# A change to a kernel

A Trainium2 kernel in raw Bass. Each change is traced through the code before it is run; then its result is given, and at the end why.

## The inputs

From the reference program:

~~~python
kernel_name = 'mk_seq_preln_d4_jaxref_r8_82fd76'
~~~

The reference program's inputs, by name, type and shape:

~~~text
L0_attn_x: float32 [2, 1024, 256]
L0_attn_Wq: float32 [256, 256]
L0_attn_bq: float32 [256]
L0_attn_Wk: float32 [256, 256]
L0_attn_bk: float32 [256]
L0_attn_Wv: float32 [256, 256]
L0_attn_bv: float32 [256]
L0_attn_Wo: float32 [256, 256]
L0_attn_bo: float32 [256]
L0_ffn_in_gamma: float32 [256]
L0_ffn_in_beta: float32 [256]
L0_ffn_agg_w: float32 [256, 256]
L0_ffn_agg_b: float32 [256]
L0_ffn_pn_gamma: float32 [256]
L0_ffn_pn_beta: float32 [256]
L0_ffn_d1_w: float32 [256, 1024]
L0_ffn_d1_b: float32 [1024]
L0_ffn_d2_w: float32 [1024, 256]
L0_ffn_d2_b: float32 [256]
L0_ffn_bc_w: float32 [256, 256]
L0_ffn_bc_b: float32 [256]
L0_ffn_gate_w: float32 [256, 256]
L0_ffn_gate_b: float32 [256]
L0_ffn_out_gamma: float32 [256]
L0_ffn_out_beta: float32 [256]
L1_attn_Wq: bfloat16 [4, 256, 256]
L1_attn_bq: bfloat16 [4, 256]
L1_attn_Wk: bfloat16 [4, 256, 256]
L1_attn_bk: bfloat16 [4, 256]
L1_attn_Wv: bfloat16 [4, 256, 256]
L1_attn_bv: bfloat16 [4, 256]
L1_attn_Wo: bfloat16 [4, 256, 256]
L1_attn_bo: bfloat16 [4, 256]
L1_ffn_w_norm: float32 [256]
L1_ffn_w_router: float32 [256, 32]
L1_ffn_w_gate: float32 [32, 256, 176]
L1_ffn_w_up: float32 [32, 256, 176]
L1_ffn_w_down: float32 [32, 176, 256]
L1_ffn_sw_gate: float32 [256, 704]
L1_ffn_sw_up: float32 [256, 704]
L1_ffn_sw_down: float32 [704, 256]
L1_ffn_w_shared_gate: float32 [256, 1]
L2_attn_ln_w: float32 [256]
L2_attn_ln_b: float32 [256]
L2_attn_in_proj_w: float32 [1288, 256]
L2_attn_dt_bias: float32 [8]
L2_attn_A_log: float32 [8]
L2_attn_Dp: float32 [8]
L2_attn_norm_w: float32 [512]
L2_attn_out_proj_w: float32 [256, 512]
L2_attn_fc1_w: float32 [1024, 256]
L2_attn_fc1_b: float32 [1024]
L2_attn_fc2_w: float32 [256, 1024]
L2_attn_fc2_b: float32 [256]
L2_ffn_gate_w: float32 [8, 256]
L2_ffn_expert_gate: float32 [8, 176, 256]
L2_ffn_expert_up: float32 [8, 176, 256]
L2_ffn_expert_down: float32 [8, 256, 176]
L2_ffn_shared_gate: float32 [352, 256]
L2_ffn_shared_up: float32 [352, 256]
L2_ffn_shared_down: float32 [256, 352]
L3_attn_w_qkvz: float32 [8192, 256]
L3_attn_w_ba: float32 [64, 256]
L3_attn_conv_w: float32 [6144, 1, 4]
L3_attn_A_log: float32 [32]
L3_attn_dt_bias: float32 [32]
L3_attn_norm_weight: float32 [64]
L3_attn_w_out: float32 [256, 2048]
L3_ffn_w_gate_up: float32 [2048, 256]
L3_ffn_w_proj: float32 [256, 1024]
~~~

## The kernel

This version passes the check below. Parts that the changes do not touch are left out, as marked.

~~~python
import numpy as np
from contextlib import ExitStack
import concourse.bass as bass
from concourse import mybir
FIRST_STAGE, LAST_STAGE = 0, 7
F32 = mybir.dt.float32
BF16 = mybir.dt.bfloat16
I32 = mybir.dt.int32
U32 = mybir.dt.uint32
ALU = mybir.AluOpType
ACT = mybir.ActivationFunctionType
AX = mybir.AxisListType
P = 128
B, S, H = 2, 1024, 256
T = B * S
NT = T // P
KC = H // P
BANK = 512
# ... lines 19 to 21 left out
        sb = lambda name, shape, dt=F32: es.enter_context(nc.sbuf_tensor(name, shape, dt))
        self.x = sb("x_resid", [P, NT, H])
        self.h = sb("h_norm", [P, NT, H])
        self.hT = sb("h_normT", [P, KC, T])
        self.ident = sb("ident", [P, P])
        self.ones = sb("ones", [P, P])
        self.eps = sb("eps", [P, 4])
        self.ps = es.enter_context(nc.psum_tensor("ps", [P, 8, BANK], F32))
class Phase:
    def __init__(self, core, tag):
        self.core, self.nc, self.tag, self.es, self.sems = core, core.nc, tag, ExitStack(), []
# ... lines 33 to 35 left out
    def __exit__(self, *a):
        done = self.es.__exit__(*a)
# ... lines 38 to 41 left out
    def sb(self, name, shape, dt=F32):
        return self.es.enter_context(self.nc.sbuf_tensor(f"{self.tag}_{name}", shape, dt))
    def sem(self, name):
        self.sems.append(self.nc.alloc_semaphore(f"{self.tag}_{name}"))
        return self.sems[-1]
# ... lines 47 to 52 left out
        block = ph.block()
        @block.sync
        def _(sp):
            sp.dma_start(core.x[:], core.dram["x"]).then_inc(loaded, 16)
            sp.wait_ge(loaded, 16)
        @block.gpsimd
        def _(pool):
            pool.memset(core.ident[:], 0.0).then_inc(filled, 1)
            pool.memset(core.ones[:], 1.0)
            for i, v in enumerate((1e-5, 1e-6, float(np.finfo(np.float32).eps), 1.0)):
                pool.memset(core.eps[:, i:i + 1], v)
            pool.wait_ge(filled, 1)
            pool.affine_select(out=core.ident[:], in_=core.ident[:], compare_op=ALU.not_equal, fill=1.0,
                               base=0, pattern=[[-1, P]], channel_multiplier=1).then_inc(shaped, 1)
            pool.wait_ge(shaped, 1)
# ... lines 68 to 71 left out
        block = ph.block()
        @block.sync
        def _(sp):
            sp.dma_start(core.dram["out"], core.x[:]).then_inc(stored, 16)
            sp.wait_ge(stored, 16)
def layer_norm(core, tag):
    nc = core.nc
    with Phase(core, tag) as ph:
# ... lines 80 to 84 left out
        h_ready, turned, copied = ph.sem("h"), ph.sem("turned"), ph.sem("copied")
        block = ph.block()
# ... lines 87 to 100 left out
        def _(act):
            act.wait_ge(mv_ready, NT)
            act.activation(std[:], mv[:, :, 1], ACT.Sqrt, bias=core.eps[:, 0:1]).then_inc(std_ready, 1)
            for u in range(NT // 2):
                act.wait_ge(turned, u + 1)
                act.activation(core.hT[:, :, u * 2 * P:(u + 1) * 2 * P],
                               core.ps[:, u % 4, :].rearrange("p (k n) -> p k n", k=KC), ACT.Copy).then_inc(copied, 1)
        @block.tensor
        def _(pe):
            for u in range(NT // 2):
                if u >= 4:
                    pe.wait_ge(copied, u - 3)
                pe.wait_ge(h_ready, 2 * u + 2)
                for k in range(KC):
                    for j in range(2):
                        c = k * 2 * P + j * P
                        last = pe.transpose(core.ps[:, u % 4, c:c + P], core.h[:, 2 * u + j, k * P:(k + 1) * P],
                                            core.ident[:])
                last.then_inc(turned, 1)
# ... lines 120 to 123 left out
NQ = S // P
def attention0(core):
    nc, ps, hT, dram = core.nc, core.ps, core.hT, core.dram
    with Phase(core, "a0") as ph:
        wqk = ph.sb("wqk", [P, HF0, KC, 4, P])
        wv, bv = ph.sb("wv", [P, KC, H]), ph.sb("bv", [P, H])
        bqk, par = ph.sb("bqk", [P, HF0, 4]), ph.sb("par", [P, PA0])
# ... lines 131 to 142 left out
        prob = ph.sb("prob", [P, 3, 2, BANK])
# ... lines 144 to 153 left out
        block = ph.block()
# ... lines 155 to 166 left out
        NW, NR = len(windows), len(rounds)
        done = [2 * n + 2 for n in range(NR)]
        end_of = {w: max(n for n, (ww, _) in enumerate(rounds) if ww == w) for w in range(NW)}
        @block.sync
        def _(sp):
            sp.dma_start(wqk[:, 0], dram["a0_wqk"][:, 0]).then_inc(wload0, 16)
            for dst, name in ((bqk, "a0_bqk"), (cos, "a0_cos"), (sin, "a0_sin"), (par, "a0_par")):
                sp.dma_start(dst[:], dram[name]).then_inc(const, 16)
            sp.dma_start(wqk[:, 1], dram["a0_wqk"][:, 1]).then_inc(wload1, 16)
            sp.dma_start(wv[:], dram["a0_wv"]).then_inc(wvload, 16)
            for dst, name in ((bv, "a0_bv"), (strip, "a0_strip"), (pick, "a0_pick"), (wo, "a0_wo")):
                sp.dma_start(dst[:], dram[name]).then_inc(const2, 16)
# ... lines 179 to 202 left out
        def _(pe):
# ... lines 204 to 263 left out
            def score(n):
                w, kt = rounds[n]
# ... lines 266 to 285 left out
            def values(n):
                w, kt = rounds[n]
# ... lines 288 to 324 left out
        def _(act):
# ... lines 326 to 341 left out
            for n, (w, kt) in enumerate(rounds):
                c0 = first_col(w, kt)
                for g in range(2):
# ... lines 345 to 348 left out
                    act.activation(prob[:, u % 3, :, c0:BANK], ps[:, 2 * (u % 3):2 * (u % 3) + 2, c0:BANK], ACT.Exp,
                                   scale=1.0 / float(np.sqrt(D0))).then_inc(probs, 1)
# ... lines 351 to 407 left out
def layout_attention0(a):
    swap = np.arange(H).reshape(-1, 2)[:, ::-1].reshape(-1)
    wqk = np.zeros((P, HF0, KC, 4, P), np.float32)
    bqk = np.zeros((P, HF0, 4), np.float32)
# ... lines 412 to 414 left out
    for f in range(HF0):
        rows = slice(f * P, (f + 1) * P)
        for c, (w, bias) in enumerate((("Wq", "bq"), ("Wk", "bk"))):
            w, bias = a["L0_attn_" + w], a["L0_attn_" + bias]
# ... lines 419 to 437 left out
class Chain:
    def __init__(self, eng, sem, base=0):
        self.eng, self.sem, self.base, self.n = eng, sem, base, 0
    def link(self, ins):
        self.n += 1
        ins.then_inc(self.sem, 1)
        self.eng.wait_ge(self.sem, self.base + self.n)
# ... lines 445 to 447 left out
def thought0(core):
    nc, ps, hT, dram = core.nc, core.ps, core.hT, core.dram
    with Phase(core, "f0") as ph:
# ... lines 451 to 464 left out
        (load, g_done, gated, summed, squared, var_sum, std_ready, t_ready, lin, a_ready, gelu, dlin, rep_ready, bc_done,
         bc_ready, dve_own, pool_own, o_ready, stat, aggr, so_ready, norm, load_first, sig, biased) = (ph.sem(n) for n in (
             "load", "g_done", "gated", "summed", "squared", "var_sum", "std", "t", "lin", "a", "gelu", "dlin", "rep", "bc_done",
             "bc", "dve", "pool", "o", "stat", "aggr", "so", "norm", "load_first", "sig", "biased"))
        block = ph.block()
        HALF = NT // B
# ... lines 471 to 473 left out
        both = lambda v: v.unsqueeze(2).broadcast_to([P, v.shape[1], B])
        over = lambda v: v.unsqueeze(1).broadcast_to([P, KC, B])
        @block.sync
        def _(sp):
            for dst, name in ((cols, "f0_cols"), (agg, "f0_agg"), (gate_w, "f0_gate_w")):
                sp.dma_start(dst[:], dram[name]).then_inc(load_first, 16)
            for dst, name in ((d1, "f0_d1"), (d2, "f0_d2"), (bc, "f0_bc"), (bc_b, "f0_bc_b"), (gate_b, "f0_row_gate_b"), (out_g, "f0_row_g"), (out_b, "f0_row_b")):
                src = dram[name]
                if name.startswith("f0_row"):
                    src = src.broadcast_to([P, H])
                sp.dma_start(dst[:], src).then_inc(load, 16)
        @block.tensor
        def _(pe):
# ... lines 487 to 504 left out
            moments(0, hT[:, :, S - 1:T:S])
# ... lines 506 to 538 left out
        def _(act):
            def gate_copy(s, j):
                act.wait_ge(g_done, 4 * s + j + 1)
                act.activation(gate[:, bass.ds(4 * s + j, 1), :].rearrange("p o n -> p (o n)"), ps[:, j, 0:H],
                               ACT.Copy).then_inc(gated, 1)
            act.wait_ge(var_sum, 1)
            act.activation(std[:], VAR, ACT.Sqrt, bias=core.eps[:, 1:2], scale=1.0 / H).then_inc(std_ready, 1)
            with act.Fori(0, STEPS0) as s:
                act.wait_ge(var_sum, s + 2)
                act.activation(std[:], VAR, ACT.Sqrt, bias=core.eps[:, 1:2], scale=1.0 / H).then_inc(std_ready, 1)
# ... lines 549 to 554 left out
            for c in range(4):
                if c == 1:
                    act.wait_ge(bc_done, 1)
                    act.activation(bcast[:], chain.rearrange("p (b n) -> p b n", b=B), ACT.Copy).then_inc(bc_ready, 1)
                act.wait_ge(biased, 4 * c + 4)
                act.activation(gate[:, 4 * c:4 * c + 4, :], gate[:, 4 * c:4 * c + 4, :], ACT.Sigmoid).then_inc(sig, 1)
            for b in range(B):
                act.wait_ge(aggr, (b + 1) * HALF)
                act.activation(so[:, b * HALF:(b + 1) * HALF], mv[:, b * HALF:(b + 1) * HALF, 1], ACT.Sqrt,
                               bias=core.eps[:, 1:2]).then_inc(so_ready, 1)
        @block.vector
        def _(dve):
# ... lines 567 to 577 left out
            own = Chain(dve, dve_own)
            norm_t(own, 0, hT[:, :, S - 1:T:S], in_g, in_b)
            dve.wait_ge(dlin, 1)
            dve.tensor_tensor(th[:], LIN[:, 0:KC, :], both(agg_b), ALU.add).then_inc(a_ready, 1)
            assert own.n == 5
            with dve.Fori(0, STEPS0) as s:
                own = Chain(dve, dve_own, 5 + 6 * s)
# ... lines 585 to 591 left out
                assert own.n == 6
            dve.wait_ge(a_ready, 2 * STEPS0 + 1)
            for b in range(B):
                for k in range(KC):
                    last = dve.tensor_copy(rep[:, k, b, :], th[:, k, b:b + 1].broadcast_to([P, P]))
            last.then_inc(rep_ready, 1)
            own = Chain(dve, dve_own, 5 + 6 * STEPS0)
# ... lines 599 to 607 left out
            def moments_own(b):
                for n in range(b * HALF, (b + 1) * HALF):
                    i = n - b * HALF
                    if i < ON_POOL:
                        dve.wait_ge(o_ready, b * ON_POOL + i + 1)
# ... lines 613 to 636 left out
        def _(pool):
# ... lines 638 to 644 left out
            own = Chain(pool, pool_own)
            for b in range(B):
                for n in range(b * HALF, b * HALF + ON_POOL):
                    pool.wait_ge(sig, n // 4 + 1)
                    own.link(pool.tensor_tensor(o[:, n, :], gate[:, n, :], bcast[:, b, :], ALU.mult))
                    pool.tensor_tensor(o[:, n, :], o[:, n, :], core.h[:, n, :], ALU.add).then_inc(o_ready, 1)
def k_major(w):
    return w.reshape(w.shape[0] // P, P, w.shape[1]).transpose(1, 0, 2)
def as_cols(v):
    return v.reshape(-1, P).T
def layout_thought0(a):
    g = lambda n: a["L0_ffn_" + n]
    cols = np.zeros((P, 16 + MC0), np.float32)
    for i, n in enumerate(("in_gamma", "in_beta", "pn_gamma", "pn_beta", "agg_b", "d2_b")):
        cols[:, 2 * i:2 * i + 2] = as_cols(g(n))
    cols[:, 16:] = as_cols(g("d1_b"))
    return {"f0_agg": k_major(g("agg_w")), "f0_bc": k_major(g("bc_w")), "f0_gate_w": k_major(g("gate_w")),
            "f0_d1": k_major(g("d1_w")), "f0_d2": k_major(g("d2_w")), "f0_cols": cols,
            "f0_bc_b": g("bc_b")[None], "f0_row_gate_b": g("gate_b")[None], "f0_row_g": g("out_gamma")[None],
            "f0_row_b": g("out_beta")[None]}
LAYERS1 = 4
QB = BANK // P
# ... lines 667 to 744 stand in the diff
                        for half in range(2):
                            i = 2 * r + half
                            if r >= 1:
# ... lines 748 to 767 stand in the diff
                for j in range(2):
                    t = 2 * u + j
                    for m in range(KC):
                        last = pe.transpose(ps[:, u % 4, j * H + m * P:j * H + (m + 1) * P], hT[:, m, t * P:(t + 1) * P],
                                            core.ident[:])
# ... lines 773 to 816 stand in the diff
                        dve.wait_ge(turned, 2 * NT * l + 2 * r + half + 1)
                        if blk >= 2:
# ... lines 819 to 830 stand in the diff
                    own.link(dve.reciprocal(rinv[:, n % 2:n % 2 + 1], rs[:, n % 2:n % 2 + 1]))
# ... lines 832 to 849 stand in the diff
E1, TOP1, F1, CAP1 = 32, 4, 176, 128
FS1 = 704
FH1 = F1 // 2
SM = [P] * (FS1 // P) + [FS1 % P]
SC = len(SM)
EG = 4
DROPPED = float(1 << 20)
def experts1(core):
    nc = core.nc
    with Phase(core, "m1") as outer:
        wv = outer.sb("wv", [P, TOP1, NT])
        gidx = outer.sb("gidx", [P, TOP1, NT], I32)
        rows_in = nc.dram_tensor("m1_rows_in", [E1 * CAP1, H], F32).ap()
        rows_out = nc.dram_tensor("m1_rows_out", [E1 * CAP1, H], F32).ap()
# ... lines 864 to 869 left out
def shared_rows(pe, core, blocks, sgu, sd, hid, gu, hid_ready, down, x_added):
    ps, hT = core.ps, core.hT
    for b, tb in enumerate(blocks):
# ... lines 873 to 882 left out
        for j in range(4):
            if b >= 1 and j % 2 == 0:
                pe.wait_ge(x_added, 4 * b + j - 2)
# ... lines 886 to 897 left out
def route1(core, rows_in, wv, gidx, sgu, sd, sgate, wgu, wd):
    nc, ps, hT, dram, x1 = core.nc, core.ps, core.hT, core.dram, core.h
    with Phase(core, "r1") as ph:
        wn, wr = ph.sb("wn", [P, H]), ph.sb("wr", [P, KC, E1 + 1])
        before, base = ph.sb("before", [P, P]), ph.sb("base", [P, E1])
# ... lines 903 to 908 left out
        prob, left = ph.sb("prob", [P, NT, pad]), ph.sb("left", [P, NT, pad])
        top = ph.sb("top", [P, NT, 8])
# ... lines 911 to 916 left out
        (load, zeroed, zero_put, consts, x_h, ss_ready, std_ready, x1_ready, turned, hT_ready, logit, ex_in, ex_ready,
         own_dve, mask_ready, counted, routed, scattered, gu, silu_ready, hid_ready, down, x_added, sg_ready, groups) = (
            ph.sem(n) for n in ("load", "zeroed", "zero_put", "consts", "x_h", "ss", "std", "x1", "turned", "hT", "logit", "ex_in",
                                "ex", "own_dve", "mask", "counted", "routed", "scattered", "gu", "silu", "hid", "down",
                                "x_added", "sg", "groups"))
        block = ph.block()
        NTB = T // BANK
        HALF = NT // 2
# ... lines 925 to 927 left out
        def _(sp):
            sp.dma_start(wn[:], dram["m1_wn"].broadcast_to([P, H])).then_inc(load, 16)
# ... lines 930 to 940 left out
        def _(pool):
            pool.memset(zero[:], 0.0).then_inc(zeroed, 1)
            pool.memset(before[:], 1.0).then_inc(consts, 1)
            pool.memset(prob[:], 2.0).then_inc(consts, 1)
# ... lines 945 to 955 left out
            for r in range(TOP1):
                pool.wait_ge(routed, r + 1)
                for t in range(NT):
                    pool.indirect_dma_start(out=rows_in, out_offset=bass.IndirectOffsetOnAxis(ap=sidx[:, r, t:t + 1], axis=0),
# ... lines 960 to 963 left out
        def _(act):
# ... lines 965 to 967 left out
            act.activation(std[:], ss[:], ACT.Sqrt, bias=core.eps[:, 1:2], scale=1.0 / H).then_inc(std_ready, 1)
            for u in range(NT // 2):
                act.wait_ge(turned, u + 1)
                act.activation(hT[:, :, u * 2 * P:(u + 1) * 2 * P], ps[:, u % 4, :].rearrange("p (k n) -> p k n", k=KC),
                               ACT.Copy).then_inc(hT_ready, 1)
# ... lines 973 to 976 left out
            act.activation(ex[:], ex[:], ACT.Exp).then_inc(ex_ready, 1)
            shared_silu(act, core, silu, gu, hid_ready, silu_ready)
        @block.tensor
        def _(pe):
            for u in range(NT // 2):
# ... lines 982 to 984 left out
                for k in range(KC):
                    for j in range(2):
                        c = k * 2 * P + j * P
                        last = pe.transpose(ps[:, u % 4, c:c + P], x1[:, 2 * u + j, k * P:(k + 1) * P], core.ident[:])
                last.then_inc(turned, 1)
# ... lines 990 to 1002 left out
            shared_rows(pe, core, range(NTB // 2), sgu, sd, hid, gu, hid_ready, down, x_added)
        @block.vector
        def _(dve):
            own = Chain(dve, own_dve)
# ... lines 1007 to 1034 left out
            dve.tensor_tensor(mask[:], left[:, :, 0:E1], prob[:, :, 0:E1], ALU.not_equal).then_inc(mask_ready, 1)
# ... lines 1036 to 1067 left out
            for tb in range(NTB // 2):
# ... lines 1069 to 1073 left out
                for j in range(4):
                    t = 4 * tb + j
                    dve.wait_ge(down, t // 2 + 1)
                    dve.scalar_tensor_tensor(out=core.x[:, t, :], in0=ps[:, 6 + j // 2, (j % 2) * H:(j % 2 + 1) * H],
                                             scalar=sgate[:, t:t + 1], in1=core.x[:, t, :], op0=ALU.mult,
                                             op1=ALU.add).then_inc(x_added, 1)
def expert_rows1(core, rows_in, rows_out, wgu, wd):
    nc, ps, dram = core.nc, core.ps, core.dram
    with Phase(core, "e1") as ph:
# ... lines 1083 to 1087 left out
        turned, xT_ready, gu, silu_ready, hid_ready, down, y_ready = (
            ph.sem(n) for n in ("turned", "xT", "gu", "silu", "hid", "down", "y"))
        block = ph.block()
# ... lines 1091 to 1166 left out
def combine1(core, rows_out, wv, gidx, sgu, sd, sgate):
    nc, ps = core.nc, core.ps
    RING = 8
    with Phase(core, "c1") as ph:
        row = ph.sb("row", [P, RING, H])
        silu, hid = ph.sb("silu", [P, 3, BANK]), ph.sb("hid", [P, 2, SC, BANK])
        fetched = [ph.sem(f"fetched{i}") for i in range(RING)]
        added, gu, silu_ready, hid_ready, down, x_added = (ph.sem(n) for n in ("added", "gu", "silu", "hid", "down", "x_added"))
        block = ph.block()
# ... lines 1176 to 1178 left out
        def _(pool):
            for n in range(NT * TOP1):
                t, r = n // TOP1, n % TOP1
                if n >= RING:
                    pool.wait_ge(added, n - RING + 1)
                pool.indirect_dma_start(out=row[:, n % RING, :], out_offset=None, in_=rows_out,
                                        in_offset=bass.IndirectOffsetOnAxis(ap=gidx[:, r, t:t + 1], axis=0),
                                        bounds_check=E1 * CAP1 - 1, oob_is_err=False).then_inc(fetched[n % RING], 16)
        @block.tensor
        def _(pe):
            shared_rows(pe, core, blocks, sgu, sd, hid, gu, hid_ready, down, x_added)
        @block.scalar
        def _(act):
            shared_silu(act, core, silu, gu, hid_ready, silu_ready)
# ... lines 1193 to 1243 left out
def affine_norm2(core):
    nc, ps, dram, h = core.nc, core.ps, core.dram, core.h
    with Phase(core, "n2") as ph:
# ... lines 1247 to 1249 left out
        load, stat, aggr, std_ready, own_dve, x_h, centred, scaled, h_ready, turned, copied = (
            ph.sem(n) for n in ("load", "stat", "aggr", "std", "own_dve", "x_h", "centred", "scaled", "h", "turned", "copied"))
        block = ph.block()
        @block.sync
        def _(sp):
            sp.dma_start(w[:], dram["s2_ln_w"].broadcast_to([P, H])).then_inc(load, 16)
            sp.dma_start(b[:], dram["s2_ln_b"].broadcast_to([P, H])).then_inc(load, 16)
        @block.gpsimd
        def _(pool):
            for t in range(NT):
                pool.tensor_tensor(core.x[:, t, :], core.x[:, t, :], h[:, t, :], ALU.add).then_inc(x_h, 1)
# ... lines 1261 to 1283 left out
        def _(act):
            act.wait_ge(aggr, NT)
            act.activation(std[:], mv[:, :, 1], ACT.Sqrt, bias=core.eps[:, 0:1]).then_inc(std_ready, 1)
            for u in range(NT // 2):
                act.wait_ge(turned, u + 1)
                act.activation(core.hT[:, :, u * 2 * P:(u + 1) * 2 * P],
                               ps[:, u % 4, :].rearrange("p (k n) -> p k n", k=KC), ACT.Copy).then_inc(copied, 1)
        @block.tensor
        def _(pe):
            for u in range(NT // 2):
                if u >= 4:
                    pe.wait_ge(copied, u - 3)
                pe.wait_ge(h_ready, 2 * u + 2)
                for k in range(KC):
                    for j in range(2):
                        c = k * 2 * P + j * P
                        last = pe.transpose(ps[:, u % 4, c:c + P], h[:, 2 * u + j, k * P:(k + 1) * P], core.ident[:])
                last.then_inc(turned, 1)
def scan2(core, y):
    nc, ps, hT, dram = core.nc, core.ps, core.hT, core.dram
# ... lines 1304 to 1312 left out
        upto, after = ph.sb("upto", [P, P]), ph.sb("after", [P, P])
# ... lines 1314 to 1328 left out
        block = ph.block()
# ... lines 1330 to 1333 left out
        def _(sp):
            for dst, name in ((wtok, "s2_wtok"), (dtb, "s2_dtb")):
                sp.dma_start(dst[:], dram[name]).then_inc(load_tok, 16)
            for dst, name in ((wbc, "s2_wbc"), (wz, "s2_wz")):
                sp.dma_start(dst[:], dram[name]).then_inc(load, 16)
            for dst, name, n in ((na, "s2_alog", NH2), (dp, "s2_dp", NH2), (nw, "s2_nw", DI2)):
                sp.dma_start(dst[:], dram[name].broadcast_to([P, n])).then_inc(load, 16)
# ... lines 1341 to 1573 left out
def mlp2(core, y):
    nc, ps, hT, dram = core.nc, core.ps, core.hT, core.dram
    NTB = T // BANK
    with Phase(core, "p2") as ph:
# ... lines 1578 to 1580 left out
        load_up, load, up, act_r, out_p, x_added = (ph.sem(n) for n in ("load_up", "load", "up", "act", "out", "x"))
        block = ph.block()
        @block.sync
        def _(sp):
            for dst, name in ((f1, "s2_f1"), (b1, "s2_b1")):
                sp.dma_start(dst[:], dram[name]).then_inc(load_up, 16)
            for dst, name in ((f2, "s2_f2"), (op, "s2_op"), (b2, "s2_b2")):
                sp.dma_start(dst[:], dram[name]).then_inc(load, 16)
# ... lines 1589 to 1615 left out
        def _(act):
            act.wait_ge(load_up, 16 * 2)
            for n in range(NTB * MC2):
                tb, m = n // MC2, n % MC2
                act.wait_ge(up, n + 1)
                if tb >= 2:
                    act.wait_ge(out_p, 4 * (tb - 1))
                act.activation(hid[:, tb % 2, m, :], ps[:, n % 4, :], ACT.Gelu_apprx_tanh, bias=b1[:, m:m + 1]).then_inc(act_r, 1)
        @block.vector
        def _(dve):
            for t in range(NT):
                dve.wait_ge(out_p, t + 1)
                dve.tensor_tensor(core.x[:, t, :], ps[:, 4 + t % 4, 0:H], core.x[:, t, :], ALU.add).then_inc(x_added, 1)
# ... lines 1629 to 1649 left out
def experts2(core):
    nc, ps, hT, dram = core.nc, core.ps, core.hT, core.dram
    NTB = T // BANK
    with Phase(core, "e2") as ph:
# ... lines 1654 to 1658 left out
        ex, prob, left = ph.sb("ex", [P, NT, E2]), ph.sb("prob", [P, NT, pad]), ph.sb("left", [P, NT, pad])
        top, w = ph.sb("top", [P, NT, 8]), ph.sb("w", [P, NT, P])
# ... lines 1661 to 1663 left out
        (load_r, load, const, logit, ex_in, ex_r, own_dve, w_r, turned, wT_r, gu, silu_r, wsp, hid_r, down, x_added) = (
            ph.sem(n) for n in ("load_r", "load", "const", "logit", "ex_in", "ex", "own_dve", "w", "turned", "wT", "gu", "silu", "wsp",
                                "hid", "down", "x"))
        block = ph.block()
        each = lambda v: v.unsqueeze(2).broadcast_to([P, NT, E2])
        @block.sync
        def _(sp):
            sp.dma_start(wr[:], dram["e2_wr"]).then_inc(load_r, 16)
            for dst, name in ((wgu, "e2_wgu"), (spread32, "e2_spread"), (wd, "e2_wd")):
                sp.dma_start(dst[:], dram[name]).then_inc(load, 16)
        @block.gpsimd
        def _(pool):
            pool.memset(prob[:], 2.0).then_inc(const, 1)
            pool.memset(w[:], 0.0).then_inc(const, 1)
            pool.wait_ge(const, 2)
            pool.memset(w[:, :, 0:1], 1.0).then_inc(const, 1)
            pool.wait_ge(load, 16 * 3)
            pool.tensor_copy(spread[:], spread32[:]).then_inc(const, 1)
# ... lines 1682 to 1812 left out
HALF = CH3
# ... lines 1814 to 1833 left out
    nc, ps, hT, dram = core.nc, core.ps, core.hT, core.dram
# ... lines 1835 to 1837 left out
        load, zp, zd, bap, beta_r, va_r, own, mag_r, ln_r, na_r, gl_r, sums, e_r = (
            ph.sem(n) for n in ("load", "zp", "zd", "bap", "beta", "va", "own", "mag", "ln", "na", "gl", "sums", "e"))
        block = ph.block()
# ... lines 1841 to 1850 left out
        def _(sp):
            sp.dma_start(ct[:], dram["d3_const"]).then_inc(load, 16)
            sp.dma_start(wba[:], dram["d3_wba"]).then_inc(load, 16)
            sp.dma_start(dtb[:], dram["d3_dtb"]).then_inc(load, 16)
            for h in range(2):
                sp.dma_start(na[64 * h:64 * h + 64], dram["d3_alog"][h:h + 1].broadcast_to([64, PAIRS3])).then_inc(load, 16)
# ... lines 1857 to 1923 left out
def heads3(core, ct, beta, gl, eg, egr, gcs):
    nc, ps, hT, dram = core.nc, core.ps, core.hT, core.dram
    with Phase(core, "h3") as ph:
# ... lines 1927 to 1936 left out
        gm, dec, xT, mT, wc, u_, pT, st = (compact(n) for n in ("gm", "dec", "xT", "mT", "wc", "u", "pT", "st"))
# ... lines 1938 to 1959 left out
        block = ph.block()
# ... lines 1961 to 1971 left out
        half = lambda g: slice(BANK * g, BANK * (g + 1))
# ... lines 1973 to 1979 left out
        turned = lambda n: ps[:, n:n + 2, :].rearrange("p a (j n) -> p a j n", n=HALF)
# ... lines 1981 to 2040 left out
        def _(pool):
# ... lines 2042 to 2052 left out
            def solve(f):
# ... lines 2054 to 2059 left out
                for k in range(DB3 - 1):
                    below, left = DB3 - 1 - k, k + 1
                    column = grid(nd)[:, k + 1:DB3, k:k + 1].broadcast_to([P, below, left])
                    row = xb[:, k * DB3:k * DB3 + left].unsqueeze(1).broadcast_to([P, below, left])
# ... lines 2064 to 2575 left out
        def _(dve):
            LINKS = 3
# ... lines 2578 to 2754 left out
NQ3 = 4
WQ3 = W3 // NQ3
class Quantize3:
    LINKS = 10
    def __init__(self, core, ph):
        self.core = core
# ... lines 2761 to 2763 left out
        self.scale = ph.sb("t3_scale", [P, WQ3 // GRP3], BF16)
        self.loaded, self.cast, self.own, self.ready = (ph.sem(f"t3_{n}") for n in ("loaded", "cast", "own", "ready"))
        self.kept = ph.sem("t3_kept")
        core.t3_q = core.nc.dram_tensor("t3_q", [P, W3], BF16).ap()
# ... lines 2768 to 2781 left out
        raw, w, hi, lo, mean, scale, thr = self.raw, self.w, self.hi, self.lo, self.mean, self.scale, self.thr
# ... lines 2783 to 2809 left out
    nc, ps = core.nc, core.ps
# ... lines 2811 to 2816 left out
        idb, turned, copied, split = (ph.sem(n) for n in ("idb", "turned", "copied", "split"))
        block = ph.block()
# ... lines 2819 to 2821 left out
        def _(sp):
            for i, load in enumerate(loads):
                piece = slice(i * W3 // PIECES, (i + 1) * W3 // PIECES)
                sp.dma_start(hi[:, piece], core.t3_q[:, piece]).then_inc(load, 16)
        @block.gpsimd
        def _(pool):
            pool.tensor_copy(identb[:], core.ident[:]).then_inc(idb, 1)
        @block.vector
        def _(dve):
            c = Chain(dve, split)
            rest = core.h[:].rearrange("p t n -> p (t n)").rearrange("p (k t) -> p k t", k=KC)
            value = core.hT[:]
            for n in range(PARTS3):
                c.link(dve.tensor_copy(hp[:, n], value))
                if n < PARTS3 - 1:
                    c.link(dve.tensor_tensor(rest, value, hp[:, n], ALU.subtract))
                value = rest
        @block.tensor
        def _(pe):
            pe.wait_ge(idb, 1)
            NU = len(turns) // 4
            for u in range(NU):
                if u % (NU // PIECES) == 0:
                    pe.wait_ge(loads[u // (NU // PIECES)], 16)
                if u >= 4:
                    pe.wait_ge(copied, u - 3)
                for j in range(4):
                    kind, i, k = turns[4 * u + j]
                    o = i * H + k * P if kind == 0 else NG + i * HID3 + k * P
                    last = pe.transpose(psb[:, u % 4, j * P:(j + 1) * P], hi[:, o:o + P], identb[:])
                last.then_inc(turned, 1)
        @block.scalar
        def _(act):
            for u in range(len(turns) // 4):
                kind, i, k = turns[4 * u]
                act.wait_ge(turned, u + 1)
                if kind == 0:
                    act.activation(wgu[:, :, i * P:(i + 2) * P].rearrange("p k (i n) -> p i k n", i=2),
                                   psb[:, u % 4, 0:BANK].rearrange("p (i k n) -> p i k n", i=2, k=KC), ACT.Copy).then_inc(copied, 1)
                else:
                    act.activation(wp[:, k:k + 2, :].rearrange("p k n -> p (k n)"), psb[:, u % 4, 0:BANK],
                                   ACT.Copy).then_inc(copied, 1)
def mlp3(core, wgu, wp, hp):
    nc, ps = core.nc, core.ps
# ... lines 2866 to 2869 left out
        gu, silu_r, hid_r, sq_r, ssum, std_r, rinv_r, out_p, x_added = (
            ph.sem(n) for n in ("gu", "silu", "hid", "sq", "ssum", "std", "rinv", "out", "x"))
        block = ph.block()
# ... lines 2873 to 2957 left out
        core = Core(nc, es, dram)
# ... lines 2959 to 2983 left out
~~~

## The check

Each version is built for the chip and then run in the instruction-level simulator with its race detector on. The run must end, and the outputs must be finite and agree with the reference within bounds. A version can fail by a data race, a semaphore race, a deadlock, NaN or inf, wrong values, a read of memory that it has not written, or a refusal by the build. The simulator fills memory that was never written with NaN and refuses most reads of bytes that still belong to an earlier tile.

## Change 1, to the kernel above

~~~diff
--- before.py
+++ after.py
@@ -667,78 +667,98 @@
 def attention1(core):
     nc, ps, hT, dram = core.nc, core.ps, core.hT, core.dram
     with Phase(core, "a1") as ph:
-        w16, b16 = ph.sb("w16", [P, LAYERS1 + 1, 4, KC, H], BF16), ph.sb("b16", [P, LAYERS1 + 1, 4, KC], BF16)
+        w16, b16 = ph.sb("w16", [P, LAYERS1, 4, KC, H], BF16), ph.sb("b16", [P, LAYERS1, 4, KC], BF16)
         w, bias = ph.sb("w", [P, 4, KC, H]), ph.sb("bias", [P, 4, KC])
-        wvo, bvo = ph.sb("wvo", [P, KC, H]), ph.sb("bvo", [P, KC])
-        qkT = ph.sb("qkT", [P, 2, KC, T])
-        v = ph.sb("v", [P, NT, H])
+        wqk, wvo = ph.sb("wqk", [P, KC, H]), ph.sb("wvo", [P, KC, H + 1])
+        bvo, bqk, bqbk = ph.sb("bvo", [P, 2, KC]), ph.sb("bqk", [P, KC]), ph.sb("bqbk", [P, 1])
+        qT, other = ph.sb("qT", [P, KC, T]), ph.sb("other", [P, KC, T])
+        v, rowc = ph.sb("v", [P, NT, H]), ph.sb("rowc", [P, NT])
         prob = ph.sb("prob", [P, 2, S])
         probT = ph.sb("probT", [P, 2, NQ, BANK])
         nmax, nbias, rs, rinv = (ph.sb(n, [P, 2]) for n in ("nmax", "nbias", "rs", "rinv"))
-        (load0, load, spare, w_ready, wvo_done, wvo_ready, bvo_ready, qk_done, qk_ready, v_done, v_ready, s_done, own_dve, nb_ready,
-         p_ready, pn_ready, turned, pT_ready, o_done, o_ready, y_done, x_added) = (ph.sem(n) for n in (
-             "load0", "load", "spare", "w", "wvo_done", "wvo", "bvo", "qk_done", "qk", "v_done", "v", "s_done", "own_dve", "nb",
-             "p", "pn", "turned", "pT", "o_done", "o", "y", "x_added"))
+        (load0, load, w_ready, wqk_done, wqk_ready, wvo_done, wvo_ready, vec_done, vec_ready, q_done, q_ready, v_done, v_ready, s_done,
+         own_dve, nb_ready, p_ready, pn_ready, turned, pT_ready, o_done, o_ready, y_done, x_added) = (ph.sem(n) for n in (
+             "load0", "load", "w", "wqk_done", "wqk", "wvo_done", "wvo", "vec_done", "vec", "q_done", "q", "v_done", "v", "s_done",
+             "own_dve", "nb", "p", "pn", "turned", "pT", "o_done", "o", "y", "x_added"))
         ternary = Quantize3(core, ph)
-        assert NQ3 == LAYERS1
+        assert NQ3 == LAYERS1 and LAYERS1 % 2 == 0
         block = ph.block()
-        NP = 2 * KC * (T // BANK)
-        def qk_blocks():
-            return [(c, m, tb) for c in range(2) for m in range(KC) for tb in range(T // BANK)]
+        flow = ((hT, other), (other, hT))
+        QBLOCKS = [(m, tb) for tb in range(T // BANK) for m in range(KC)]
+        NV = len(QBLOCKS)
+        SPAN = 1.0 / 16.0
         @block.sync
         def _(sp):
             sp.dma_start(b16[:, 0:LAYERS1], dram["a1_b"]).then_inc(load0, 16)
             sp.dma_start(w16[:, 0], dram["a1_w"][:, 0]).then_inc(load0, 16)
             sp.dma_start(w16[:, 1:LAYERS1], dram["a1_w"][:, 1:]).then_inc(load, 16)
             ternary.transfers(sp)
-        @block.gpsimd
-        def _(pool):
-            pool.memset(w16[:, LAYERS1], 0.0).then_inc(spare, 1)
-            pool.memset(b16[:, LAYERS1], 0.0).then_inc(spare, 1)
         @block.tensor
         def _(pe):
-            with pe.Fori(0, LAYERS1) as l:
+            def prepare(l):
                 pe.wait_ge(w_ready, 2 * l + 2)
+                for n, (left, right, done) in enumerate(((0, 1, wqk_done), (2, 3, wvo_done))):
+                    for m in range(KC):
+                        for k in range(KC):
+                            last = pe.matmul(ps[:, n, m * H:(m + 1) * H], w[:, left, k, m * P:(m + 1) * P], w[:, right, k, :],
+                                             start=(k == 0), stop=(k == KC - 1))
+                    last.then_inc(done, 1)
+                for n, (left, right) in enumerate(((3, 2), (1, 0), (0, 1))):
+                    for m in range(KC):
+                        for k in range(KC):
+                            pe.matmul(ps[:, 2, n * KC + m:n * KC + m + 1], w[:, left, k, m * P:(m + 1) * P], bias[:, right, k:k + 1],
+                                      start=(k == 0), stop=(k == KC - 1))
+                for k in range(KC):
+                    last = pe.matmul(ps[:, 2, 3 * KC:3 * KC + 1], bias[:, 0, k:k + 1].broadcast_to([P, P]), bias[:, 1, k:k + 1],
+                                     start=(k == 0), stop=(k == KC - 1))
+                last.then_inc(vec_done, 1)
+            def weighted(l, blk):
+                b = blk * QB // NQ
+                pe.wait_ge(pT_ready, 2 * NT * l + 2 * QB * (blk + 1))
                 for m in range(KC):
+                    if blk >= 1:
+                        pe.wait_ge(o_ready, 8 * l + 2 * blk + m - 1)
+                    for kt in range(NQ):
+                        last = pe.matmul(ps[:, 6 + m, :], v[:, b * NQ + kt, m * P:(m + 1) * P], probT[:, blk % 2, kt, :],
+                                         start=(kt == 0), stop=(kt == NQ - 1))
+                    last.then_inc(o_done, 1)
+            def layer(l, xT):
+                pe.wait_ge(wqk_ready, l + 1)
+                for n, (m, tb) in enumerate(QBLOCKS):
+                    if n == 1:
+                        pe.wait_ge(wvo_ready, l + 1)
+                    if n == 2:
+                        pe.wait_ge(vec_ready, l + 1)
+                    if n >= 4:
+                        pe.wait_ge(q_ready, NV * l + n - 3)
+                    if m == 0 and tb == T // BANK - 1 and l > 0:
+                        pe.wait_ge(o_ready, 8 * l)
                     for k in range(KC):
-                        pe.matmul(ps[:, 6, m * H:(m + 1) * H], w[:, 2, k, m * P:(m + 1) * P], w[:, 3, k, :],
-                                  start=(k == 0), stop=(k == KC - 1))
-                for m in range(KC):
+                        last = pe.matmul(ps[:, n % 4, :], wqk[:, k, m * P:(m + 1) * P], xT[:, k, tb * BANK:(tb + 1) * BANK],
+                                         start=(k == 0), stop=(k == KC - 1))
+                    last.then_inc(q_done, 1)
+                for t in range(NT):
+                    if t >= 2:
+                        pe.wait_ge(v_ready, NT * l + t - 1)
                     for k in range(KC):
-                        last = pe.matmul(ps[:, 7, m:m + 1], w[:, 3, k, m * P:(m + 1) * P], bias[:, 2, k:k + 1],
+                        last = pe.matmul(ps[:, 4 + t % 2, 0:H + 1], xT[:, k, t * P:(t + 1) * P], wvo[:, k, :],
                                          start=(k == 0), stop=(k == KC - 1))
-                last.then_inc(wvo_done, 1)
-                for n, (c, m, tb) in enumerate(qk_blocks()):
-                    if n >= 4:
-                        pe.wait_ge(qk_ready, NP * l + n - 3)
-                    for k in range(KC):
-                        last = pe.matmul(ps[:, n % 4, :], w[:, c, k, m * P:(m + 1) * P],
-                                         hT[:, k, tb * BANK:(tb + 1) * BANK], start=(k == 0), stop=(k == KC - 1))
-                    last.then_inc(qk_done, 1)
-                pe.wait_ge(wvo_ready, l + 1)
-                for u in range(NT // 2):
-                    if u >= 2:
-                        pe.wait_ge(v_ready, 8 * l + u - 1)
-                    for j in range(2):
-                        t = 2 * u + j
-                        for k in range(KC):
-                            last = pe.matmul(ps[:, 4 + u % 2, j * H:(j + 1) * H], hT[:, k, t * P:(t + 1) * P],
-                                             wvo[:, k, :], start=(k == 0), stop=(k == KC - 1))
                     last.then_inc(v_done, 1)
-                pe.wait_ge(qk_ready, NP * l + NP)
-                pe.wait_ge(v_ready, 8 * l + 8)
-                pe.wait_ge(bvo_ready, l + 1)
+                pe.wait_ge(q_ready, NV * l + NV)
+                pe.wait_ge(v_ready, NT * l + NT)
                 for n in range(NT + 1):
                     if n < NT:
-                        b, q = n // NQ, n % NQ
+                        b = n // NQ
                         if n >= 2:
                             pe.wait_ge(p_ready, NT * l + n - 1)
                         for half in range(2):
                             for k in range(KC):
-                                last = pe.matmul(ps[:, 2 * (n % 2) + half, :], qkT[:, 0, k, n * P:(n + 1) * P],
-                                                 qkT[:, 1, k, b * S + half * BANK:b * S + (half + 1) * BANK],
+                                last = pe.matmul(ps[:, 2 * (n % 2) + half, :], qT[:, k, n * P:(n + 1) * P],
+                                                 xT[:, k, b * S + half * BANK:b * S + (half + 1) * BANK],
                                                  start=(k == 0), stop=(k == KC - 1))
                         last.then_inc(s_done, 1)
+                    if n > QB and n % QB == 1:
+                        weighted(l, n // QB - 1)
                     if n >= 1:
                         r = n - 1
                         pe.wait_ge(pn_ready, NT * l + r + 1)
@@ -748,20 +768,15 @@
                                 pe.wait_ge(pT_ready, 2 * NT * l + i - 1)
                             for j in range(4):
                                 kt = 4 * half + j
-                                last = pe.transpose(ps[:, 4 + half, j * P:(j + 1) * P],
-                                                    prob[:, r % 2, kt * P:(kt + 1) * P], core.ident[:])
+                                last = pe.transpose(ps[:, 4 + half, j * P:(j + 1) * P], prob[:, r % 2, kt * P:(kt + 1) * P], core.ident[:])
                             last.then_inc(turned, 1)
-                        if r % QB == QB - 1:
-                            b, blk = r // NQ, r // QB
-                            pe.wait_ge(pT_ready, 2 * NT * l + 2 * r + 2)
-                            for m in range(KC):
-                                if blk >= 1:
-                                    pe.wait_ge(o_ready, 8 * l + 2 * blk + m - 1)
-                                for kt in range(NQ):
-                                    last = pe.matmul(ps[:, 6 + m, :], v[:, b * NQ + kt, m * P:(m + 1) * P],
-                                                     probT[:, blk % 2, kt, :], start=(kt == 0), stop=(kt == NQ - 1))
-                                last.then_inc(o_done, 1)
-                pe.wait_ge(o_ready, 8 * l + 8)
+                if l + 1 < LAYERS1:
+                    prepare(l + 1)
+                weighted(l, NT // QB - 1)
+            prepare(0)
+            for l in range(LAYERS1):
+                layer(l, flow[l % 2][0])
+            pe.wait_ge(o_ready, 8 * LAYERS1)
             for u in range(NT // 2):
                 if u >= 4:
                     pe.wait_ge(x_added, u - 3)
@@ -773,44 +788,59 @@
                 last.then_inc(y_done, 1)
         @block.scalar
         def _(act):
-            act.wait_ge(load0, 32)
-            act.activation(w[:], w16[:, 0], ACT.Copy).then_inc(w_ready, 1)
-            act.activation(bias[:], b16[:, 0], ACT.Copy).then_inc(w_ready, 1)
-            act.wait_ge(spare, 2)
-            with act.Fori(0, LAYERS1) as l:
-                act.wait_ge(wvo_done, l + 1)
-                act.activation(wvo[:], ps[:, 6, :].rearrange("p (m n) -> p m n", m=KC), ACT.Copy).then_inc(wvo_ready, 1)
-                act.wait_ge(w_ready, 2 * l + 2)
-                for n, (c, m, tb) in enumerate(qk_blocks()):
-                    act.wait_ge(qk_done, NP * l + n + 1)
-                    act.activation(qkT[:, c, m, tb * BANK:(tb + 1) * BANK], ps[:, n % 4, :], ACT.Identity,
-                                   bias=bias[:, c, m:m + 1]).then_inc(qk_ready, 1)
+            def product(l):
+                act.wait_ge(wqk_done, l + 1)
+                act.activation(wqk[:], ps[:, 0, :].rearrange("p (m n) -> p m n", m=KC), ACT.Copy).then_inc(wqk_ready, 1)
+            def output(l, s, blk):
+                for m in range(KC):
+                    act.wait_ge(o_done, 8 * l + 2 * blk + m + 1)
+                    act.activation(flow[s][1][:, m, blk * BANK:(blk + 1) * BANK], ps[:, 6 + m, :], ACT.Identity,
+                                   bias=bvo[:, s, m:m + 1]).then_inc(o_ready, 1)
+            def layer(l, s):
+                act.wait_ge(vec_ready, l + 1)
+                for n, (m, tb) in enumerate(QBLOCKS):
+                    act.wait_ge(q_done, NV * l + n + 1)
+                    act.activation(qT[:, m, tb * BANK:(tb + 1) * BANK], ps[:, n % 4, :], ACT.Identity,
+                                   bias=bqk[:, m:m + 1]).then_inc(q_ready, 1)
+                if l + 1 < LAYERS1:
+                    act.activation(w[:], w16[:, l + 1], ACT.Copy).then_inc(w_ready, 1)
+                    act.activation(bias[:], b16[:, l + 1], ACT.Copy).then_inc(w_ready, 1)
                 for n in range(NT):
                     act.wait_ge(nb_ready, NT * l + n + 1)
                     if n >= 2:
                         act.wait_ge(turned, 2 * NT * l + 2 * n - 2)
                     act.activation(prob[:, n % 2, :], ps[:, 2 * (n % 2):2 * (n % 2) + 2, :].rearrange("p a n -> p (a n)"),
-                                   ACT.Exp, bias=nbias[:, n % 2:n % 2 + 1], scale=1.0 / 16.0,
+                                   ACT.Exp, bias=nbias[:, n % 2:n % 2 + 1], scale=SPAN,
                                    accum_out=rs[:, n % 2:n % 2 + 1]).then_inc(p_ready, 1)
-                    if n >= 1 and (n - 1) % QB == QB - 1:
-                        output(act, l, (n - 1) // QB, o_done, o_ready, hT, ps, bvo)
-                act.wait_ge(load, 16)
-                act.activation(w[:], w16[:, bass.ds(l + 1, 1), :, :, :].rearrange("p o c k n -> p (o c) k n"),
-                               ACT.Copy).then_inc(w_ready, 1)
-                act.activation(bias[:], b16[:, bass.ds(l + 1, 1), :, :].rearrange("p o c k -> p (o c) k"),
-                               ACT.Copy).then_inc(w_ready, 1)
-                output(act, l, NT // QB - 1, o_done, o_ready, hT, ps, bvo)
+                    if n > QB and n % QB == 1:
+                        output(l, s, n // QB - 1)
+                if l + 1 < LAYERS1:
+                    product(l + 1)
+                output(l, s, NT // QB - 1)
+            act.wait_ge(load0, 32)
+            act.activation(w[:], w16[:, 0], ACT.Copy).then_inc(w_ready, 1)
+            act.activation(bias[:], b16[:, 0], ACT.Copy).then_inc(w_ready, 1)
+            product(0)
+            act.wait_ge(load, 16)
+            for l in range(LAYERS1):
+                layer(l, l % 2)
         @block.vector
         def _(dve):
-            with dve.Fori(0, LAYERS1) as l:
-                own = Chain(dve, own_dve, 2 * NT * l)
+            def vectors(l, s):
                 dve.wait_ge(wvo_done, l + 1)
-                dve.tensor_tensor(bvo[:], ps[:, 7, 0:KC], bias[:, 3, :], ALU.add).then_inc(bvo_ready, 1)
-                ternary.quantize(dve, l)
-                for u in range(NT // 2):
-                    dve.wait_ge(v_done, 8 * l + u + 1)
-                    dve.tensor_copy(v[:, 2 * u:2 * u + 2, :],
-                                    ps[:, 4 + u % 2, :].rearrange("p (t n) -> p t n", t=2)).then_inc(v_ready, 1)
+                dve.tensor_copy(wvo[:, :, 0:H], ps[:, 1, :].rearrange("p (m n) -> p m n", m=KC)).then_inc(wvo_ready, 1)
+                dve.wait_ge(vec_done, l + 1)
+                dve.tensor_tensor(bvo[:, s, :], ps[:, 2, 0:KC], bias[:, 3, :], ALU.add)
+                dve.tensor_copy(bqk[:], ps[:, 2, KC:2 * KC])
+                dve.tensor_copy(bqbk[:], ps[:, 2, 3 * KC:3 * KC + 1])
+                dve.tensor_copy(wvo[:, :, H:H + 1].rearrange("p k o -> p (k o)"), ps[:, 2, 2 * KC:3 * KC]).then_inc(vec_ready, 1)
+            def layer(l, s):
+                own = Chain(dve, own_dve, LINKS * NT * l)
+                dve.wait_ge(vec_ready, l + 1)
+                for t in range(NT):
+                    dve.wait_ge(v_done, NT * l + t + 1)
+                    dve.tensor_scalar(rowc[:, t:t + 1], ps[:, 4 + t % 2, H:H + 1], bqbk[:, 0:1], None, ALU.add)
+                    dve.tensor_copy(v[:, t, :], ps[:, 4 + t % 2, 0:H]).then_inc(v_ready, 1)
                 def transposed(r):
                     blk, q = r // QB, r % QB
                     for half in range(2):
@@ -819,12 +849,13 @@
                             dve.wait_ge(o_done, 8 * l + 2 * blk - 2)
                         dve.tensor_copy(probT[:, blk % 2, 4 * half:4 * half + 4, q * P:(q + 1) * P],
                                         ps[:, 4 + half, :].rearrange("p (k n) -> p k n", k=4)).then_inc(pT_ready, 1)
+                dve.wait_ge(v_ready, NT * l + NT)
                 for n in range(NT):
+                    top, neg, row = nmax[:, n % 2:n % 2 + 1], nbias[:, n % 2:n % 2 + 1], rowc[:, n:n + 1]
                     dve.wait_ge(s_done, NT * l + n + 1)
-                    own.link(dve.tensor_reduce(nmax[:, n % 2:n % 2 + 1],
-                                               ps[:, 2 * (n % 2):2 * (n % 2) + 2, :].rearrange("p a n -> p (a n)"), AX.X, ALU.max))
-                    dve.tensor_scalar(nbias[:, n % 2:n % 2 + 1], nmax[:, n % 2:n % 2 + 1], -1.0 / 16.0, None,
-                                      ALU.mult).then_inc(nb_ready, 1)
+                    own.link(dve.tensor_reduce(top, ps[:, 2 * (n % 2):2 * (n % 2) + 2, :].rearrange("p a n -> p (a n)"), AX.X, ALU.max))
+                    own.link(dve.tensor_scalar(top, top, row, -SPAN, ALU.add, ALU.mult))
+                    dve.scalar_tensor_tensor(out=neg, in0=row, scalar=SPAN, in1=top, op0=ALU.mult, op1=ALU.add).then_inc(nb_ready, 1)
                     if n >= 1:
                         transposed(n - 1)
                     dve.wait_ge(p_ready, NT * l + n + 1)
@@ -832,18 +863,20 @@
                     dve.tensor_scalar(prob[:, n % 2, :], prob[:, n % 2, :], rinv[:, n % 2:n % 2 + 1], None,
                                       ALU.mult).then_inc(pn_ready, 1)
                 transposed(NT - 1)
-                assert own.n == 2 * NT
+                assert own.n == 3 * NT
+                if l + 1 < LAYERS1:
+                    vectors(l + 1, 1 - s)
+                ternary.quantize(dve, l)
+            LINKS = 3
+            vectors(0, 0)
+            for l in range(LAYERS1):
+                layer(l, l % 2)
             for u in range(NT // 2):
                 dve.wait_ge(y_done, u + 1)
                 xs = core.x[:, 2 * u:2 * u + 2, :]
                 dve.tensor_tensor(xs, ps[:, u % 4, :].rearrange("p (t n) -> p t n", t=2), xs, ALU.add).then_inc(x_added, 1)
-def output(act, l, blk, o_done, o_ready, hT, ps, bvo):
-    for m in range(KC):
-        act.wait_ge(o_done, 8 * l + 2 * blk + m + 1)
-        act.activation(hT[:, m, blk * BANK:(blk + 1) * BANK], ps[:, 6 + m, :], ACT.Identity,
-                       bias=bvo[:, m:m + 1]).then_inc(o_ready, 1)
 def layout_attention1(a):
-    ws = [a["L1_attn_Wq"], a["L1_attn_Wk"], a["L1_attn_Wv"].transpose(0, 2, 1), a["L1_attn_Wo"]]
+    ws = [a["L1_attn_W" + n].transpose(0, 2, 1) for n in "qkv"] + [a["L1_attn_Wo"]]
     bs = [a["L1_attn_" + n] for n in ("bq", "bk", "bv", "bo")]
     return {"a1_w": np.stack([np.stack([k_major(w[l]) for w in ws], 1) for l in range(LAYERS1)], 1),
             "a1_b": np.stack([np.stack([as_cols(b[l]) for b in bs], 1) for l in range(LAYERS1)], 1)}
~~~

### Trace

1. The hunks in order.
 - Buffers: `w16`, `b16` lose the spare layer; `qkT` becomes `qT` plus `other`; `wqk`, `bqk`, `bqbk`, `rowc` are new; `wvo` gains column H; `bvo` gets two slots. Semaphores `wqk_*`, `vec_*`, `q_*` replace `qk_*`, `bvo_ready`, `spare`.
 - The pool memsets go away.
 - PE: the `Fori` becomes a Python loop; `prepare` uses banks 0, 1, 2; q uses banks 0-3, v banks 4-5, scores 0-3, transposes 4-5, `weighted` 6-7.
 - ACT: `product`, `output`, `layer`; the result goes to `flow[s][1]`.
 - DVE: `vectors`, `layer`, three links per n, `ternary.quantize` moved to the layer's end.
 - Layout: Wq and Wk are now transposed too.

2. Space per partition. `w16` falls from 20480 to 16384 bytes. `qT` plus `other` is 32768, the same as `qkT`. The additions are `wqk` 2048, the extra `wvo` columns 8, `rowc` 64 and a few small vectors. The total shrinks. Column H of v ends at 257 fp32 of a 512-column bank.

3. Is the algebra right? `w[:, 0]` holds WqT[o,i] and `w[:, 1]` holds WkT[o,j]. Bank 0 gets the sum over o, which is (Wq Wk^T)[i,j]. With `wqk[:, k, m*P:...]` as stationary, q becomes x·Wq·Wk^T. The pair (1,0) gives Wk·bq in columns KC:2KC, read as `bqk`. The pair (0,1) gives Wq·bk in 2KC:3KC, read into column H. The pair (3,2) gives the old `bvo` product. Column 6 is bq·bk on all partitions through the broadcast stationary operand. The score lacks only a term constant over keys, which softmax cancels. The bias is `(max+row)*-SPAN + row*SPAN`, which is -SPAN·max, the correct shift for the raw PSUM scores.

4. Does an accumulation group clear another's bits? In bank 2 each column's k=0 and k=1 are adjacent before the next `start`. The Trainium skill (PSUM page) says `first_mm` clears bits over the bank and not data, so finished columns keep their sums. Banks 0 and 1 run m=0 to its end before m=1.

5. Are banks 0-2 free for `prepare(l+1)`? PE has passed `pn_ready` NT*l+16, which needs DVE's wait on `p_ready` NT*l+16; exps 14 and 15 and their reductions are done. At the next layer, q block 0 waits for `wqk_ready` (ACT read bank 0), block 1 for `wvo_ready` (DVE read bank 1), block 2 for `vec_ready` (bank 2). Bank 3 was last read by exp 15. Block 4 waits `q_ready` 8l+1 before reusing bank 0. `NV` is 8.

6. Does q read `xT` before it is written? For l=1, `xT` is `other`. `weighted(0,3)` with m=1 waits `o_ready >= 6`, so outputs 0-2 are complete before tb=0, 1, 2. Block n=6 (m=0, tb=3) waits `o_ready >= 8`. All of `other` is written by then. Key blocks in the scores come later still. `NQ`=8, `QB`=4, so four output blocks of two increments match 8l.

7. Can `output` overwrite a live source? In layer 0 it writes `other` while scores read `hT`. In layer 1 it writes `hT`, whose layer 0 readers precede the PE matmul that increments `o_done`; the Trainium skill (TensorE page) states that matmuls complete in program order. Layer 3 has s=1 and writes `hT`, which the last transposes read after `o_ready >= 32`.

8. Weights and vectors. `w_ready` is 2 before layer 0 and 2l+4 after layer l's copies; `prepare(l+1)` waits 2l+4. ACT overwrites `w` after `vec_ready` l+1 and all q blocks, so `prepare(l)` and DVE's read of `bias` are over. `bvo[:, 1-s]` is rewritten by `vectors(l+1)`; its last reader is `output(l-1,3)`, ordered by PE's `o_ready >= 8l` and later `s_done`. `bqk` was last read before `q_ready` 8l+8. `wvo` is rewritten after `wvo_done` l+2, issued behind every v matmul. `w16[:, l+1]` follows `act.wait_ge(load, 16)`; both parts used first are covered by `load0` 32.

9. DVE hazards on its own results. The Trainium skill warns that queue order alone leaves a read-after-write stale. `bqbk` is written before the instruction that increments `vec_ready`, and `layer` waits for it. `rowc` writes are followed by a copy that increments `v_ready`, and `dve.wait_ge(v_ready, NT * l + NT)` precedes the first use. Reduce to `top` is linked, and `top` to `scalar_tensor_tensor` is linked. With the reciprocal that is 3 per n, 48 per layer: base 0, 48, 96, 144, agreeing with `LINKS * NT * l` and the assert. `LINKS` is bound before `layer` is called. `nbias` slot n%2 was read by exp n-2, covered by DVE's `p_ready` wait.

10. v and transposes. v at t=2 waits `v_ready` 16l+1 for bank 4; t=15 waits 16l+14. The first v of layer l+1 needs bank 4 free: `weighted(l,3)` waited `pT_ready` 32(l+1). The first transpose follows `v_ready` 16l+16. `v` itself is rewritten only after `v_done` of the new layer, behind `weighted(l-1,3)` on PE.

11. Moved `weighted` calls: is there a cycle? At n=5 PE issues score 5, then waits `pT_ready` 32l+8. DVE in its n=4 trip has `s_done` 5 and `turned` for r=3, issued by PE at n=4, so it gets there. ACT exp 5 needs `turned` 32l+8, also issued, then waits `o_done` 8l+1, which `weighted` gives. At n=9, `weighted(l,1)` waits `o_ready` 8l+1 and 8l+2, produced after exp 5. `transposed(8)` waits `o_done` 8l+2, `transposed(12)` waits 8l+4, from n=5 and n=9. n=13 is the same pattern. Banks 6-7 for block 0 of a new layer are free through `o_ready >= 8l`.

12. Layer end. PE: `prepare(l+1)`, then `weighted(l,3)`. ACT: `product(l+1)`, then `output(l,3)`. DVE: `transposed(15)`, `vectors(l+1)`, quantize. The orders agree; `w_ready` came before the exps. At l=3 all the preparation is skipped on each engine. DVE reaches the residual adds after the last quantize, and PE's `x_added` wait from u=4 merely delays.

13. Quantize now gets a Python integer for l and is still called four times with 0 to 3. Its body is left out; its printed buffers and semaphores (`t3_*`) are separate.

14. Operand legality. `tensor_tensor` into `bvo` takes one PSUM input. `tensor_scalar` takes an SBUF pointer scalar with an immediate, both fp32. DVE and ACT read PSUM and write fp32 SBUF. Two forms stay slightly open: the zero-step stationary `bias[...].broadcast_to([P, P])`, and `rearrange("p k o -> p (k o)")` with step 257 and a trailing size of 1. Each can be described by one [step, count] pair per dimension; the Trainium skill does not say anything against a zero step there.

15. Weighing. No uncovered access or cycle was found. The riskiest new access is q reading the previous output before the layer has finished; `pe.wait_ge(o_ready, 8 * l)` together with the wait inside `weighted(l-1,3)` closes it. What remains is rounding from the reassociated scores feeding later routing, and builder handling of the two forms in step 14. The forecast is a pass.

Verdict before the run: it passes the check (chance of passing: 83 in 100).

### Result

The version passed the check. It also gave the right result on a Trainium2 chip.

## Why change 1 passed

A near version failed with a data race:

~~~text
PsumBankConflict: PSUM bank conflict (core 0): PE WRITE(ps) and the earlier DVE READ(ps) both use PSUM bank 1, partitions 0-31, and nothing orders them: the earlier instruction is DVE instruction #1200 and engine PE is only synchronized with DVE instructions through #1199.
Prior Instruction I-9159 : DVE TensorCopy wait:S[a1_wvo_done]>=5 out=[dt.float32@a1_wvo_set:[[514, 128], [257, 2], [1, 256]]] in=[dt.float32@ps_set+512:[[4096, 128], [1, 512]]]  update:S[a1_wvo]++1
[cut]
~~~

From that version to this one (the hunks that bear on the fault; 5 others are left out):

~~~diff
--- before.py
+++ after.py
@@ -775,5 +771,6 @@
                                 last = pe.transpose(ps[:, 4 + half, j * P:(j + 1) * P], prob[:, r % 2, kt * P:(kt + 1) * P], core.ident[:])
                             last.then_inc(turned, 1)
-                prepare(l + 1)
+                if l + 1 < LAYERS1:
+                    prepare(l + 1)
                 weighted(l, NT // QB - 1)
             prepare(0)
@@ -817,5 +815,6 @@
                     if n > QB and n % QB == 1:
                         output(l, s, n // QB - 1)
-                product(l + 1)
+                if l + 1 < LAYERS1:
+                    product(l + 1)
                 output(l, s, NT // QB - 1)
             act.wait_ge(load0, 32)
@@ -867,5 +865,6 @@
                 transposed(NT - 1)
                 assert own.n == 3 * NT
-                vectors(l + 1, 1 - s)
+                if l + 1 < LAYERS1:
+                    vectors(l + 1, 1 - s)
                 ternary.quantize(dve, l)
             LINKS = 3
~~~

The easiest place to break is the tail after the last layer. There PE writes `ps[:, u % 4, ...]` for u = 0 to 3, banks 0 to 3, with no `x_added` wait; only `pe.wait_ge(o_ready, 8 * LAYERS1)` stands in front, and that is ACT's semaphore.

In the near version `prepare(l + 1)` and `vectors(l + 1, 1 - s)` also ran at l = 3. The message prints that extra DVE read: a TensorCopy waiting `a1_wvo_done` >= 5, out `a1_wvo_set`, in bank 1, update `a1_wvo`. Its count of 5 would be awaited only by a fifth `layer`, through `pe.wait_ge(wvo_ready, l + 1)`, and there is none. PE knows DVE through #1199, likely the last copy into `probT`; the read is #1200. The PE writer is not identified by instruction; likely it is the u = 1 transposes.

`if l + 1 < LAYERS1:` removes the product and its reader together. The last use of banks 0 to 3 is then the scores, and PE has passed `pn_ready` 64, behind exp 15 and DVE's reductions. In layers 0 to 2 the product stays, and the next layer's waits on `wqk_ready`, `wvo_ready` and `vec_ready` guard banks 0, 1 and 2.

The rule that nothing may leave two engines unordered on one bank is in the message and in the Trainium skill (PSUM page).

The trace in hindsight. The forecast was right. Step 5 lists the waits that free banks 0 to 3, and step 12 sees that preparation is skipped at l = 3. Neither tests the tail's transposes into banks 0 to 3 against the last DVE read. Step 12 looks only at the `x_added` wait, so the riskiest spot is closed by implication. The access step 15 calls riskiest is closed soundly by `pe.wait_ge(o_ready, 8 * l)` for the last token block and by the `o_ready` wait inside `weighted(l-1,3)` for the three before it, as steps 6 and 15 say.

The result settles both forms left open in step 14 and the rounding doubt in step 15, on the simulator and on the chip run. Step 13 rests on the left-out body of `quantize`.

To carry over. When a loop prepares the next iteration's operands in PSUM, check the last trip: either the preparation is skipped on every engine, or code after the loop that uses the same banks must wait for the readers whose semaphores only a further iteration would have awaited.
